# A change to a kernel

A Trainium2 kernel in raw Bass. Each change is traced through the code before it is run; then its result is given, and at the end why.

## The inputs

From the reference program:

~~~python
kernel_name = 'mk_seq_preln_d1_jaxref_r8_ae5e54'
~~~

The reference program's inputs, by name, type and shape:

~~~text
L0_attn_x: float32 [4, 512, 128]
L0_attn_Wd_q_w: float32 [128, 64]
L0_attn_Wd_q_b: float32 [64]
L0_attn_Wu_q_w: float32 [64, 128]
L0_attn_Wu_q_b: float32 [128]
L0_attn_Wq_r_w: float32 [64, 128]
L0_attn_Wq_r_b: float32 [128]
L0_attn_Wk_r_w: float32 [128, 128]
L0_attn_Wk_r_b: float32 [128]
L0_attn_Wd_kv_w: float32 [128, 64]
L0_attn_Wd_kv_b: float32 [64]
L0_attn_Wu_k_w: float32 [64, 128]
L0_attn_Wu_k_b: float32 [128]
L0_attn_Wu_v_w: float32 [64, 128]
L0_attn_Wu_v_b: float32 [128]
L0_attn_Wo_w: float32 [128, 128]
L0_attn_Wo_b: float32 [128]
L0_ffn_Wr: float32 [128, 64]
L0_ffn_br: float32 [64]
L0_ffn_Wup: float32 [64, 128, 32]
L0_ffn_bup: float32 [64, 32]
L0_ffn_Wgate: float32 [64, 128, 32]
L0_ffn_bgate: float32 [64, 32]
L0_ffn_Wdown: float32 [64, 32, 128]
L0_ffn_bdown: float32 [64, 128]
~~~

## The kernel

This version passes the check below.

~~~python
from contextlib import ExitStack
import concourse.bass as bass
from concourse import mybir
F32 = mybir.dt.float32
BF16 = mybir.dt.bfloat16
I32 = mybir.dt.int32
ALU = mybir.AluOpType
ACT = mybir.ActivationFunctionType
AX = mybir.AxisListType.X
P = 128
B, S, D = 4, 512, 128
NT = S // P
H, HD = 16, 8
LAT = 64
E, HE = 64, 32
GRP, TOPK = 64, 16
TOK = B * S
BUDGET = TOK // GRP * TOPK
HALF = TOK // 2
NB = HALF // GRP
NE = E * HE // P
EPT = P // HE
SCALE = 1.0 / float(H + LAT + LAT) ** 0.5
EPS = 1e-5
QROWS = 48
MROWS = 2
KST = QROWS + MROWS
NPRE, NPOST = 9, 7
NQ = 4
UQ = 2 * NT
NQUAD = B * NQ
ST_LAG = 22
PV_LAG = 5
PT = 8
SLOTS = 16 * NQUAD + ST_LAG + 2 * PV_LAG + 2
DIGITS = 8
WD, WKR, WKRS, WR, WO = 0, 128, 256, 384, 448
WUQ, WQR, WQRS = 0, 128, 256
WUK, WUV = 0, 128
CBD, CCQ, CAQ, CBQ, CCK, CAK, CBK, CUP, CGT = 0, 1, 2, 3, 4, 5, 6, 7, 23
KCOS, KSIN, KID, KTRI, KBLK, KH01, KPAIR, KPREV, KONE = 0, 512, 1024, 1152, 1280, 1408, 1536, 1664, 1792
KEND = 1920
def pre_base(b):
    return b * NPRE + max(b - 2, 0) * NPOST
def post_base(b):
    return min(b + 3, B) * NPRE + b * NPOST
def pre_slot(b, k):
    return 64 * (b - 1) + 2 + 3 * k if b else k - NPRE
POST_AT = [30, 33, 36, 39, 46, 49, 56]
def post_slot(b, k):
    return 64 * (b + 1) + POST_AT[k]
def nat_use(n):
    return n + max(0, (n + 13) // 16 - 1)
def mt_use(g):
    return min(16 * (g + 1) + 3, 16 * NQUAD) + g
def build(nc, x, wa, wb, cols, rows, wup, wgate, wdown, bdown, cst, selc, kdig, out):
    ctx = ExitStack()
    with ctx:
        def sb(name, shape, dt=F32):
            return ctx.enter_context(nc.sbuf_tensor(name, shape, dt))
        def sem(name):
            return ctx.enter_context(nc.semaphore(name))
        parts_dram = nc.dram_tensor("parts_dram", (B, 2, 2, 3 * 8, 8 * S), BF16, kind="Internal").ap()
        wa_s = sb("wa_s", [P, 576])
        wb_s = sb("wb_s", [P, 384])
        cols_s = sb("cols_s", [P, 39])
        rows_s = sb("rows_s", [P, 320])
        wup_s = sb("wup_s", [P, NE * P])
        wgate_s = sb("wgate_s", [P, NE * P])
        wdown_s = sb("wdown_s", [P, NE, P])
        bdown_s = sb("bdown_s", [E, P])
        cst_s = sb("cst_s", [P, KEND])
        selc_s = sb("selc_s", [96, 8 * P])
        sel_s = sb("sel_s", [96, 8 * P], BF16)
        kdig_s = sb("kdig_s", [P, DIGITS, 16], I32)
        ident = cst_s[:, KID:KID + P]
        identb = sb("identb", [P, P], BF16)
        cosT, sinT = cst_s[:, KCOS:KCOS + S], cst_s[:, KSIN:KSIN + S]
        xin = sb("xin", [P, B, NT, P])
        xbo = sb("xbo", [P, NT, P])
        stats = sb("stats", [P, NT, 6])
        mv = sb("mv", [P, NT, 2])
        rstd = sb("rstd", [P, NT])
        vare = sb("vare", [P, NT])
        half_neg = sb("half_neg", [P, NT])
        xn = sb("xn", [P, NT, P])
        xnT = sb("xnT", [P, S])
        ctT = sb("ctT", [P, S])
        rope = sb("rope", [P, 2, 3, S])
        parts = sb("parts", [P, 2, 3, S], BF16)
        qst = sb("qst", [P, 2, 8, S], BF16)
        kst = sb("kst", [P, 2, 8, S], BF16)
        vaug = sb("vaug", [P, 2, NT, H, 32])
        mx = sb("mx", [P, 2, NT, 4])
        mpart = sb("mpart", [P, 2, NT, MROWS, 4], BF16)
        mts = sb("mts", [4 * MROWS, 2, S], BF16)
        pt = sb("pt", [P, PT, 2, S])
        osb = sb("osb", [P, 2, S])
        rden = sb("rden", [P, 2, NT * 8])
        ot = sb("ot", [P, NT, P])
        otT = sb("otT", [P, NT, P])
        x2 = sb("x2", [P, B, NT, P])
        x2T = sb("x2T", [P, TOK])
        sc = sb("sc", [P, NT, E])
        srow = sb("srow", [P, 3, NT])
        scT = sb("scT", [P, HALF])
        pt_f = pt[:, :, :, :].rearrange("p a b t -> p (a b t)")
        ping = [pt_f[:, 0:HALF], pt_f[:, HALF:2 * HALF]]
        other = pt_f[:, 2 * HALF:3 * HALF]
        kst_f = kst[:, :, :, :].rearrange("p a h t -> p (a h t)")
        fsp = kst_f[:, 0:3 * HALF].rearrange("p (c t) -> p c t", c=3)
        msf = kst_f[0:E, 3 * HALF:3 * HALF + 2 * TOK].bitcast(F32)
        fs = qst[0:96, :, :, :].rearrange("p a h t -> p (a h t)")[:, 0:2 * TOK].rearrange("p (a t) -> p a t", a=2)
        gsum = sb("gsum", [P, NB])
        gmin = sb("gmin", [P, NB])
        cand = sb("cand", [P, 16], I32)
        ge = sb("ge", [P, 16, NB])
        cnt = sb("cnt", [P, 16])
        prefix = sb("prefix", [P, 1], I32)
        pick = sb("pick", [P, 16])
        gt = sb("gt", [P, NB])
        eq = sb("eq", [P, NB])
        gr = sb("gr", [P, 6, NB])
        one = sb("one", [P, 16])
        rt = sb("rt", [P, 40])
        trow = sb("trow", [1, 2 * P])
        rtok = sb("rtok", [P, B * NT])
        vaug_f = vaug[:, :, :, :, :].rearrange("p a k h c -> p (a k h c)").rearrange("p (n t) -> p n t", t=S)
        act_s, u_s, h_s, yT = vaug_f[:, 0:2], vaug_f[:, 2:4], vaug_f[:, 4:7], vaug_f[:, 7]
        y_s = sb("y_s", [P, 2, NT, P])
        bank = [ctx.enter_context(nc.psum_tensor(f"bank{i}", [P, 512], F32)) for i in range(2)]
        stp = ctx.enter_context(nc.psum_tensor("stp", [P, 2, 2, S], F32))
        obank = ctx.enter_context(nc.psum_tensor("obank", [P, S], F32))
        misc = ctx.enter_context(nc.psum_tensor("misc", [P, 512], F32))
        loaded_w = sem("loaded_w")
        loaded_x = [sem(f"loaded_x{b}") for b in range(B)]
        loaded_ffn = sem("loaded_ffn")
        consts_ready = sem("consts_ready")
        vzero = sem("vzero")
        misc_filled = sem("misc_filled")
        misc_free = sem("misc_free")
        xn_ready = sem("xn_ready")
        var_ready = sem("var_ready")
        rstd_ready = sem("rstd_ready")
        parts_ready = sem("parts_ready")
        parts_stored = [sem(f"parts_stored{b}") for b in range(B)]
        stacks_ready = [sem(f"stacks_ready{i}") for i in range(2)]
        nat_filled = sem("nat_filled")
        nat_free = sem("nat_free")
        mparts_ready = sem("mparts_ready")
        mrows_ready = [sem(f"mrows_ready{i}") for i in range(2)]
        st_filled = sem("st_filled")
        exp_done = sem("exp_done")
        pv_done = sem("pv_done")
        o_out = sem("o_out")
        xbo_ready = sem("xbo_ready")
        xn2_ready = sem("xn2_ready")
        logits_ready = sem("logits_ready")
        rexp_ready = sem("rexp_ready")
        sc_ready = sem("sc_ready")
        swap_in = sem("swap_in")
        swapped = sem("swapped")
        rmat_in = sem("rmat_in")
        rmat_out = sem("rmat_out")
        fsp_ready = sem("fsp_ready")
        fs_ready = sem("fs_ready")
        den_done = sem("den_done")
        up_filled = sem("up_filled")
        gate_filled = sem("gate_filled")
        mask_filled = sem("mask_filled")
        silu_done = sem("silu_done")
        u_done = sem("u_done")
        h_done = sem("h_done")
        down_done = sem("down_done")
        yT_ready = sem("yT_ready")
        yt_filled = sem("yt_filled")
        y_ready = sem("y_ready")
        stored = [sem("stored0"), sem("stored1")]
        dve_step = sem("dve_step")
        pool_step = sem("pool_step")
        block = ctx.enter_context(nc.Block())
        def h2(q, g1):
            return 4 * (q // 2) + 2 * g1 + q % 2
        @block.sync
        def _(sp):
            sp.dma_start(xin[:, 0], x[0].rearrange("(p i) d -> p i d", i=NT)).then_inc(loaded_x[0], 16)
            for dst, src in ((wa_s[:, :], wa), (wb_s[:, :], wb), (cols_s[:, :], cols),
                             (rows_s[:, :], rows[0].partition_broadcast(P)), (cst_s[:, :], cst)):
                sp.dma_start(dst, src).then_inc(loaded_w, 16)
            for b in range(1, B):
                sp.dma_start(xin[:, b], x[b].rearrange("(p i) d -> p i d", i=NT)).then_inc(loaded_x[b], 16)
            for dst, src in ((wup_s[:, :], wup), (wgate_s[:, :], wgate),
                             (wdown_s[:, :, :], wdown.rearrange("p (n d) -> p n d", n=NE)),
                             (bdown_s[:, :], bdown), (selc_s[:, :], selc),
                             (kdig_s[:, :, :], kdig.rearrange("p (s k) -> p s k", k=16))):
                sp.dma_start(dst, src).then_inc(loaded_ffn, 16)
            def stack(b):
                for a in range(2):
                    sp.wait_ge(parts_ready, 2 * b + a + 1)
                    for hp in range(2):
                        sp.dma_start(parts_dram[b, a, hp].rearrange("(c d) (h t) -> (d h) c t", c=3, h=8),
                                     parts[64 * hp:64 * hp + 64, a]).then_inc(parts_stored[b], 16)
                sp.wait_ge(parts_stored[b], 64)
                if b >= 2:
                    sp.wait_ge(st_filled, 32 * (b - 1))
                for hp in range(2):
                    for r0, reps in ((0, 3), (24, 2), (40, 1)):
                        src = parts_dram[b, 0, hp, 0:8 * reps]
                        r = 64 * hp + r0
                        sp.dma_start(qst[r:r + 8 * reps, b % 2], src.rearrange("r (h t) -> r h t", h=8))\
                          .then_inc(stacks_ready[b % 2], 16)
                    for c in range(6):
                        part = (0, 0, 0, 1, 1, 2)[c]
                        src = parts_dram[b, 1, hp, 8 * part:8 * part + 8]
                        r = 64 * hp + 8 * c
                        sp.dma_start(kst[r:r + 8, b % 2], src.rearrange("r (h t) -> r h t", h=8))\
                          .then_inc(stacks_ready[b % 2], 16)
            def mrows(g):
                b, q = divmod(g, NQ)
                sp.wait_ge(nat_free, mt_use(g) + 1)
                for p in range(MROWS):
                    for hp in range(2):
                        a = h2(q, 0)
                        r, m = 64 * hp + QROWS + p, 4 * p + 2 * hp
                        sp.dma_start(qst[r:r + 1, b % 2, a:a + 3:2, :], mts[m:m + 2, g % 2, :])\
                          .then_inc(mrows_ready[g % 2], 16)
            stack(0)
            for b in range(B):
                for q in range(NQ):
                    if q == 2 and b + 1 < B:
                        stack(b + 1)
                    mrows(NQ * b + q)
            sp.wait_ge(swap_in, 1)
            for k in range(2):
                sp.dma_start(other[64 * k:64 * k + 64, :], ping[1][64 - 64 * k:128 - 64 * k, :]).then_inc(swapped, 16)
            sp.wait_ge(fsp_ready, 3)
            for half in range(2):
                c = slice(half * HALF, half * HALF + HALF)
                sp.dma_start(msf[:, c], ping[0][64 * half:64 * half + 64, :]).then_inc(fs_ready, 16)
                for part in range(3):
                    for eg in range(2):
                        r = 64 * half + 32 * eg
                        sp.dma_start(fs[32 * part:32 * part + 32, eg, c], fsp[r:r + 32, part, :])\
                          .then_inc(fs_ready, 16)
            for blk in range(B):
                sp.wait_ge(y_ready, blk + 1)
                sp.dma_start(out[blk].rearrange("(p i) d -> p i d", i=NT), y_s[:, blk % 2])\
                  .then_inc(stored[blk % 2], 16)
            for k in range(2):
                sp.wait_ge(stored[k], 16 * B // 2)
        @block.gpsimd
        def _(pool):
            steps = [0]
            def link(ins):
                steps[0] += 1
                ins.then_inc(pool_step, 1)
                pool.wait_ge(pool_step, steps[0])
            def rsqrt(k):
                pool.wait_ge(var_ready, k + 1)
                pool.tensor_tensor(rstd[:, :], vare[:, :], half_neg[:, :], ALU.pow).then_inc(rstd_ready, 1)
            link(pool.memset(half_neg[:, :], -0.5))
            rsqrt(0)
            pool.memset(vaug[:, :, :, :, :], 0.0).then_inc(pool_step, 1)
            steps[0] += 1
            pool.memset(kst[:, :, :, :], 1.0).then_inc(vzero, 1)
            pool.wait_ge(pool_step, steps[0])
            v = vaug[:, :, :, :, :].rearrange("p a k (f j) c -> p (a k f) j c", j=2)
            for j in range(2):
                pool.memset(v[:, :, j, 16 * j + 8:16 * j + 9], 1.0).then_inc(vzero, 1)
            pool.wait_ge(loaded_w, 80)
            pool.tensor_copy(identb[:, :], ident).then_inc(consts_ready, 1)
            def split(b):
                for a in range(2):
                    pool.wait_ge(misc_free, pre_base(b) + 5 + 3 * a)
                    link(pool.tensor_tensor(rope[:, a, 2], rope[:, a, 2], rope[:, a, 1], ALU.add))
                    if b:
                        pool.wait_ge(parts_stored[b - 1], 64)
                    link(pool.tensor_copy(parts[:, a, 0], rope[:, a, 2]))
                    link(pool.tensor_tensor(rope[:, a, 1], rope[:, a, 2], parts[:, a, 0], ALU.subtract))
                    link(pool.tensor_copy(parts[:, a, 1], rope[:, a, 1]))
                    pool.tensor_tensor(parts[:, a, 2], rope[:, a, 1], parts[:, a, 1], ALU.subtract)\
                        .then_inc(parts_ready, 1)
            def residual(b):
                pool.wait_ge(loaded_x[b], 16)
                if b:
                    pool.wait_ge(misc_free, post_base(b - 1) + 4)
                pool.tensor_tensor(xbo[:, :, :], xin[:, b],
                                   rows_s[:, 128:256].unsqueeze(1).broadcast_to([P, NT, P]), ALU.add)\
                    .then_inc(xbo_ready, 1)
            k = 1
            for b in range(B + 2):
                if b < B:
                    if b:
                        rsqrt(k)
                        k += 1
                    split(b)
                if b == 0:
                    residual(0)
                if 2 <= b:
                    rsqrt(k)
                    k += 1
                    if b - 1 < B:
                        residual(b - 1)
            pool.wait_ge(loaded_ffn, 96)
            pool.tensor_copy(sel_s[:, :], selc_s[:, :]).then_inc(consts_ready, 1)
        @block.scalar
        def _(act):
            def pre_task(b, k):
                base = pre_base(b) + k + 1
                if k == 0:
                    act.wait_ge(misc_filled, base)
                    if b:
                        act.wait_ge(misc_free, base - 1)
                    nc.scalar.activation(xnT[:, :].rearrange("d (p i) -> d i p", i=NT),
                                         misc[:, :].rearrange("d (i p) -> d i p", i=NT), ACT.Copy)\
                        .then_inc(misc_free, 1)
                if k == 1:
                    act.wait_ge(misc_filled, base)
                    nc.scalar.activation(ctT[:, :], misc[:, :], ACT.Identity, bias=cols_s[:, CBD:CBD + 1])\
                        .then_inc(misc_free, 1)
            def post_task(b, k):
                base = post_base(b) + k + 1
                if k == 2:
                    act.wait_ge(misc_filled, base)
                    nc.scalar.activation(otT[:, :, :], misc[:, :], ACT.Copy).then_inc(misc_free, 1)
                if k == 4:
                    act.wait_ge(misc_filled, base)
                    nc.scalar.activation(x2T[:, S * b:S * b + S].rearrange("d (p i) -> d i p", i=NT),
                                         misc[:, :].rearrange("d (i p) -> d i p", i=NT), ACT.Copy)\
                        .then_inc(misc_free, 1)
                if k == 6:
                    half, c = b // 2, (b % 2) * S
                    act.wait_ge(misc_filled, base)
                    nc.scalar.activation(scT[64 * half:64 * half + 64, c:c + S],
                                         misc[64 * half:64 * half + 64, :], ACT.Copy).then_inc(misc_free, 1)
            def router_exp(b):
                act.wait_ge(logits_ready, b + 1)
                nc.scalar.activation(sc[:, :, :], sc[:, :, :], ACT.Exp).then_inc(rexp_ready, 1)
            def ffn_out(blk):
                act.wait_ge(down_done, NE * (blk + 1))
                if blk:
                    act.wait_ge(yt_filled, blk)
                nc.scalar.activation(yT, obank[:, :], ACT.Copy).then_inc(yT_ready, 1)
            act.wait_ge(loaded_w, 80)
            for k in range(2):
                pre_task(0, k)
            for n in range(SLOTS + 64):
                u = (n - ST_LAG) // 2
                if (n - ST_LAG) % 2 == 0 and 0 <= u < UQ * NQUAD:
                    act.wait_ge(st_filled, u + 1)
                    if u >= PT:
                        act.wait_ge(pv_done, (u - PT) // 2 + 1)
                    nc.scalar.activation(pt[:, u % PT], stp[:, u % 2], ACT.Exp, scale=SCALE)\
                        .then_inc(exp_done, 1)
                if (n - ST_LAG) % 2 == 0 and u % UQ == 2 and (u // UQ) % 2 == 0 and 0 < u // UQ <= NQUAD:
                    g = u // UQ - 1
                    s = (g % NQ) // 2
                    act.wait_ge(pv_done, NT * (g + 1))
                    if g >= NQ:
                        act.wait_ge(misc_filled, post_base(g // NQ - 1) + s + 1)
                    nc.scalar.activation(osb[:, s], obank[:, :], ACT.Copy).then_inc(o_out, 1)
                for b in range(1, B):
                    for k in range(2):
                        if n == pre_slot(b, k):
                            pre_task(b, k)
                for b in range(B):
                    for k in (2, 4, 6):
                        if n == post_slot(b, k):
                            post_task(b, k)
                    if n == post_slot(b, 5) + 2:
                        router_exp(b)
            act.wait_ge(loaded_ffn, 96)
            for t in range(B * NE):
                n = t % NE
                act.wait_ge(up_filled, t + 1)
                if t >= 2:
                    act.wait_ge(u_done, t - 1)
                nc.scalar.activation(act_s[:, t % 2], bank[t % 2][:, :], ACT.Silu,
                                     bias=cols_s[:, CUP + n:CUP + n + 1]).then_inc(silu_done, 1)
                if t % NE == 1 and t > NE:
                    ffn_out(t // NE - 1)
            ffn_out(B - 1)
        @block.tensor
        def _(pe):
            def tile_w(c):
                return wa_s[:, c:c + P]
            def pre_task(b, k):
                base = pre_base(b) + k
                if base:
                    pe.wait_ge(misc_free, base)
                if k == 0:
                    pe.wait_ge(xn_ready, b + 1)
                    for i in range(NT):
                        last = nc.tensor.transpose(misc[:, P * i:P * i + P], xn[:, i], ident)
                elif k == 1:
                    last = nc.tensor.matmul(misc[:, :], tile_w(WD), xnT[:, :], start=True, stop=True)
                elif k in (2, 3, 4):
                    c = (WQR, WQRS, WUQ)[k - 2]
                    last = nc.tensor.matmul(misc[:, :], wb_s[0:64, c:c + P], ctT[0:64, :], start=True, stop=True)
                elif k in (5, 6):
                    last = nc.tensor.matmul(misc[:, :], tile_w((WKR, WKRS)[k - 5]), xnT[:, :], start=True, stop=True)
                elif k == 7:
                    last = nc.tensor.matmul(misc[:, :], wb_s[64:128, WUK:WUK + P], ctT[64:128, :],
                                            start=True, stop=True)
                else:
                    for i in range(NT):
                        last = nc.tensor.matmul(misc[:, P * i:P * i + P], ctT[64:128, P * i:P * i + P],
                                                wb_s[64:128, WUV:WUV + P], start=True, stop=True)
                last.then_inc(misc_filled, 1)
            def post_task(b, k):
                pe.wait_ge(misc_free, post_base(b) + k)
                if k in (0, 1):
                    pe.wait_ge(o_out, 2 * b + k + 1)
                    for i in range(NT):
                        last = nc.tensor.transpose(misc[:, P * i:P * i + P], osb[:, k, i::NT], ident)
                elif k == 2:
                    for i in range(NT):
                        last = nc.tensor.transpose(misc[:, P * i:P * i + P], ot[:, i], ident)
                elif k == 3:
                    for i in range(NT):
                        last = nc.tensor.matmul(misc[:, P * i:P * i + P], otT[:, i], tile_w(WO), start=True, stop=True)
                elif k == 4:
                    pe.wait_ge(xn2_ready, b + 1)
                    for i in range(NT):
                        last = nc.tensor.transpose(misc[:, P * i:P * i + P], xn[:, i], ident)
                elif k == 5:
                    for i in range(NT):
                        c = S * b + P * i
                        last = nc.tensor.matmul(misc[:, E * i:E * i + E], x2T[:, c:c + P], wa_s[:, WR:WR + E],
                                                start=True, stop=True)
                else:
                    pe.wait_ge(sc_ready, b + 1)
                    half = b // 2
                    for i in range(NT):
                        last = nc.tensor.matmul(misc[64 * half:64 * half + 64, P * i:P * i + P], sc[:, i], ident,
                                                start=True, stop=True)
                last.then_inc(misc_filled, 1)
            def nat(n):
                g, i = divmod(n, 16)
                b, q = divmod(g, NQ)
                t, g1, hp = i // 4, i // 2 % 2, i % 2
                if i == 0 and q == 0:
                    pe.wait_ge(stacks_ready[b % 2], 16 * 18 * (b // 2 + 1))
                use = nat_use(n)
                if use >= 2:
                    pe.wait_ge(nat_free, use - 1)
                r, h = 64 * hp, h2(q, g1)
                nc.tensor.matmul(bank[use % 2][:, :], qst[r:r + QROWS, b % 2, h, P * t:P * t + P],
                                 kst[r:r + QROWS, b % 2, h, :], start=True, stop=True).then_inc(nat_filled, 1)
            def max_rows(g):
                use = mt_use(g)
                pe.wait_ge(nat_free, use - 1)
                pe.wait_ge(mparts_ready, g + 1)
                o = bank[use % 2][0:4 * MROWS, 0:S // 2].bitcast(BF16)
                for t in range(NT):
                    last = nc.tensor.transpose(o[:, P * t:P * t + P],
                                               mpart[:, g % 2, t].rearrange("p a b -> p (a b)"), identb[:, :])
                last.then_inc(nat_filled, 1)
            def scores(u):
                g, k = divmod(u, UQ)
                b, q = divmod(g, NQ)
                kt, g1 = divmod(k, 2)
                if k == 0:
                    pe.wait_ge(mrows_ready[g % 2], 16 * 2 * MROWS * (g // 2 + 1))
                if u >= 2:
                    pe.wait_ge(exp_done, u - 1)
                h = h2(q, g1)
                for hp in range(2):
                    r = 64 * hp
                    last = nc.tensor.matmul(stp[:, u % 2, hp], kst[r:r + KST, b % 2, h, P * kt:P * kt + P],
                                            qst[r:r + KST, b % 2, h, :], start=True, stop=True)
                last.then_inc(st_filled, 1)
            def weigh(v):
                g, kt = divmod(v, NT)
                b, q = divmod(g, NQ)
                j = q % 2
                pe.wait_ge(exp_done, 2 * v + 2)
                if kt == 0:
                    pe.wait_ge(misc_free, pre_base(b) + NPRE)
                if kt == 0 and j == 0 and g:
                    pe.wait_ge(o_out, g // 2)
                for hp in range(2):
                    for g1 in range(2):
                        c = 32 * (2 * hp + g1)
                        last = nc.tensor.matmul(obank[c:c + 32, :], vaug[:, b % 2, kt, 8 * hp + h2(q, g1)],
                                                pt[:, (2 * v + g1) % PT, hp], start=(j == 0 and kt == 0),
                                                stop=(j == 1 and kt == NT - 1), tile_position=(0, c))
                last.then_inc(pv_done, 1)
            pe.wait_ge(loaded_w, 80)
            pe.wait_ge(consts_ready, 1)
            for k in range(NPRE):
                pre_task(0, k)
            pe.wait_ge(vzero, 3)
            for n in range(SLOTS + 64):
                if n < 16 * NQUAD:
                    nat(n)
                if n >= 16 and n % 16 == 2 and n // 16 <= NQUAD:
                    max_rows(n // 16 - 1)
                if (n - ST_LAG) % 2 == 0 and n >= ST_LAG:
                    u = (n - ST_LAG) // 2
                    if u < UQ * NQUAD:
                        scores(u)
                    if u >= PV_LAG and (u - PV_LAG) % 4 == 0 and u - PV_LAG < UQ * NQUAD:
                        weigh((u - PV_LAG) // 2)
                        weigh((u - PV_LAG) // 2 + 1)
                for b in range(1, B):
                    for k in range(NPRE):
                        if n == pre_slot(b, k):
                            pre_task(b, k)
                for b in range(B):
                    for k in range(NPOST):
                        if n == post_slot(b, k):
                            post_task(b, k)
            def summed(k, jobs):
                pe.wait_ge(rmat_in, k + 1)
                for c, w, mat, rhs in jobs:
                    last = nc.tensor.matmul(misc[:, c:c + w], cst_s[:, mat:mat + P], rhs, start=True, stop=True)
                last.then_inc(rmat_out, 1)
            for s in range(DIGITS):
                summed(s, [(0, 16, KONE, cnt[:, :])])
            summed(DIGITS, [(0, 1, KONE, one[:, 0:1]), (1, NB, KTRI, eq[:, :]), (17, NB, KBLK, eq[:, :]),
                            (33, 1, KH01, one[:, 1:2])])
            pe.wait_ge(rmat_in, DIGITS + 2)
            nc.tensor.transpose(misc[0:1, 0:P], one[:, 4:5], ident).then_inc(rmat_out, 1)
            pe.wait_ge(rmat_in, DIGITS + 3)
            nc.tensor.transpose(misc[:, P:P + 1], trow[0:1, P:2 * P], ident[0:1, 0:1]).then_inc(rmat_out, 1)
            summed(DIGITS + 3, [(0, 2, KPAIR, one[:, 6:8]), (2, 1, KPREV, one[:, 8:9])])
            pe.wait_ge(fsp_ready, 3)
            for k in range(B // 2 * NT):
                c, i = S * (k // NT), k % NT
                last = nc.tensor.matmul(misc[:, k:k + 9:8], ping[0][:, c + i:c + S:NT],
                                        cst_s[:, KBLK:KBLK + 65:64], start=True, stop=True)
            last.then_inc(den_done, 1)
            pe.wait_ge(loaded_ffn, 96)
            pe.wait_ge(consts_ready, 2)
            pe.wait_ge(fs_ready, 16 * 14)
            def down(t):
                blk, n = divmod(t, NE)
                pe.wait_ge(h_done, t + 1)
                if n == 0:
                    if blk:
                        pe.wait_ge(yT_ready, blk)
                    nc.tensor.matmul(obank[:, :], bdown_s[:, :], msf[:, S * blk:S * blk + S], start=True, stop=False)
                nc.tensor.matmul(obank[:, :], wdown_s[:, n], h_s[:, t % 3], start=False, stop=n == NE - 1)\
                    .then_inc(down_done, 1)
            def back(blk):
                pe.wait_ge(yT_ready, blk + 1)
                pe.wait_ge(y_ready, blk + 0) if blk else pe.wait_ge(den_done, 1)
                for i in range(NT):
                    last = nc.tensor.transpose(misc[:, P * i:P * i + P], vaug_f[:, 7, i::NT], ident)
                last.then_inc(yt_filled, 1)
            for t in range(B * NE):
                blk, n = divmod(t, NE)
                xb = x2T[:, S * blk:S * blk + S]
                if t >= 2:
                    pe.wait_ge(silu_done, t - 1)
                nc.tensor.matmul(bank[t % 2][:, :], wup_s[:, P * n:P * n + P], xb, start=True, stop=True)\
                    .then_inc(up_filled, 1)
                if t >= 2:
                    pe.wait_ge(u_done, t - 1)
                nc.tensor.matmul(stp[:, 0, t % 2], wgate_s[:, P * n:P * n + P], xb, start=True, stop=True)\
                    .then_inc(gate_filled, 1)
                if t >= 2:
                    pe.wait_ge(h_done, t - 1)
                nc.tensor.matmul(stp[:, 1, t % 2], sel_s[:, P * (n % 8):P * (n % 8) + P],
                                 fs[:, n // 8, S * blk:S * blk + S], start=True, stop=True).then_inc(mask_filled, 1)
                if t >= 2:
                    down(t - 2)
                if n == 5 and blk:
                    back(blk - 1)
            down(B * NE - 2)
            down(B * NE - 1)
            back(B - 1)
        @block.vector
        def _(dve):
            steps = [0]
            V = nc.vector
            def link(ins):
                steps[0] += 1
                ins.then_inc(dve_step, 1)
                dve.wait_ge(dve_step, steps[0])
            def norm_stats(src):
                for i in range(NT):
                    last = V.bn_stats(stats[:, i], src[:, i])
                link(last)
                for i in range(NT):
                    last = V.bn_aggr(mv[:, i], stats[:, i])
                link(last)
                V.tensor_scalar(vare[:, :], mv[:, :, 1], EPS, None, ALU.add).then_inc(var_ready, 1)
            def norm_apply(src, k):
                dve.wait_ge(rstd_ready, k + 1)
                for i in range(NT):
                    last = V.tensor_scalar(xn[:, i], src[:, i], mv[:, i, 0:1], rstd[:, i:i + 1],
                                           ALU.subtract, ALU.mult)
                return last
            first_norm, second_norm = (0, 1, 2, 4), (3, 5, 6, 7)
            def pre_stats(b):
                dve.wait_ge(loaded_x[b], 16)
                norm_stats(xin[:, b])
            def pre_norm(b):
                norm_apply(xin[:, b], first_norm[b]).then_inc(xn_ready, 1)
            def pre_task(b, k):
                dve.wait_ge(misc_filled, pre_base(b) + k + 1)
                if k in (2, 3, 5, 6):
                    a, c = divmod(k - 2, 3)
                    if b:
                        dve.wait_ge(parts_ready, 2 * (b - 1) + a + 1)
                    col = ((CAQ, CBQ), (CAK, CBK))[a][c]
                    V.scalar_tensor_tensor(out=rope[:, a, c], in0=misc[:, :], scalar=cols_s[:, col:col + 1],
                                           in1=(cosT, sinT)[c], op0=ALU.add, op1=ALU.mult).then_inc(misc_free, 1)
                elif k in (4, 7):
                    a = (k - 4) // 3
                    col = (CCQ, CCK)[a]
                    dve.wait_ge(misc_free, pre_base(b) + k)
                    V.scalar_tensor_tensor(out=rope[:, a, 2], in0=misc[:, :], scalar=cols_s[:, col:col + 1],
                                           in1=rope[:, a, 0], op0=ALU.add, op1=ALU.add).then_inc(misc_free, 1)
                elif k == 8:
                    dve.wait_ge(vzero, 3)
                    if b >= 2:
                        dve.wait_ge(pv_done, NT * NQ * (b - 1))
                    m = misc[:, :].rearrange("p (k f j d) -> p (k f) j d", k=NT, j=2, d=HD)
                    bv = rows_s[:, 0:128].rearrange("p (f j d) -> p f j d", j=2, d=HD)
                    vv = vaug[:, b % 2].rearrange("p k (f j) c -> p k f j c", j=2)
                    mm = misc[:, :].rearrange("p (k f j d) -> p k f j d", k=NT, j=2, d=HD)
                    for j in range(2):
                        last = V.tensor_tensor(vv[:, :, :, j, 16 * j:16 * j + HD], mm[:, :, :, j, :],
                                               bv[:, :, j, :].unsqueeze(1).broadcast_to([P, NT, H // 2, HD]), ALU.add)
                        if j == 0:
                            link(last)
                    last.then_inc(misc_free, 1)
            def post_task(b, k):
                if k in (0, 1, 3, 5):
                    dve.wait_ge(misc_filled, post_base(b) + k + 1)
                if k in (0, 1):
                    m = misc[:, :].rearrange("p (r c) -> p r c", c=16)
                    link(V.reciprocal(rden[:, k], m[:, :, 8]))
                    V.tensor_tensor(ot[:, :, 64 * k:64 * k + 64].rearrange("p i (r d) -> p i r d", d=HD),
                                    misc[:, :].rearrange("p (i r c) -> p i r c", i=NT, c=16)[:, :, :, 0:HD],
                                    rden[:, k].rearrange("p (i r) -> p i r", i=NT)
                                    .unsqueeze(3).broadcast_to([P, NT, 8, HD]), ALU.mult).then_inc(misc_free, 1)
                elif k == 3:
                    dve.wait_ge(xbo_ready, b + 1)
                    V.tensor_tensor(x2[:, b], misc[:, :].rearrange("p (i d) -> p i d", d=P), xbo[:, :, :], ALU.add)\
                        .then_inc(misc_free, 1)
                    dve.wait_ge(misc_free, post_base(b) + k + 1)
                    norm_stats(x2[:, b])
                elif k == 5:
                    V.tensor_tensor(sc[:, :, :], misc[:, 0:NT * E].rearrange("p (i e) -> p i e", e=E),
                                    rows_s[:, 256:320].unsqueeze(1).broadcast_to([P, NT, E]), ALU.add)\
                        .then_inc(misc_free, 1)
                    dve.wait_ge(misc_free, post_base(b) + k + 1)
                    link(V.tensor_reduce(srow[:, 0], sc[:, :, :], AX, ALU.max))
                    V.tensor_tensor(sc[:, :, :], sc[:, :, :], srow[:, 0].unsqueeze(2).broadcast_to([P, NT, E]),
                                    ALU.subtract).then_inc(logits_ready, 1)
            def router_norm(b):
                dve.wait_ge(rexp_ready, b + 1)
                link(V.tensor_reduce(srow[:, 1], sc[:, :, :], AX, ALU.add))
                link(V.reciprocal(srow[:, 2], srow[:, 1]))
                V.tensor_tensor(sc[:, :, :], sc[:, :, :], srow[:, 2].unsqueeze(2).broadcast_to([P, NT, E]),
                                ALU.mult).then_inc(sc_ready, 1)
            def row_max(n):
                g, i = divmod(n, 16)
                t, c = i // 4, 2 * (i % 2) + i // 2 % 2
                use = nat_use(n)
                dve.wait_ge(nat_filled, use + 1)
                V.tensor_reduce(mx[:, g % 2, t, c:c + 1], bank[use % 2][:, :], AX, ALU.max).then_inc(nat_free, 1)
            def max_parts(g):
                dve.wait_ge(nat_free, nat_use(16 * g + 15) + 1)
                if g >= 2:
                    dve.wait_ge(nat_filled, mt_use(g - 2) + 1)
                m = mx[:, g % 2]
                link(V.tensor_scalar(mpart[:, g % 2, :, 0], m, -1.0, None, ALU.mult))
                V.scalar_tensor_tensor(out=mpart[:, g % 2, :, 1], in0=m, scalar=-1.0, in1=mpart[:, g % 2, :, 0],
                                       op0=ALU.mult, op1=ALU.subtract).then_inc(mparts_ready, 1)
            def max_rows(g):
                use = mt_use(g)
                dve.wait_ge(nat_filled, use + 1)
                if g >= 2:
                    dve.wait_ge(mrows_ready[g % 2], 32 * MROWS * (g // 2))
                V.tensor_copy(mts[:, g % 2, :], bank[use % 2][0:4 * MROWS, 0:S // 2].bitcast(BF16))\
                    .then_inc(nat_free, 1)
            pre_stats(0)
            pre_norm(0)
            dve.wait_ge(loaded_w, 80)
            for k in range(2, NPRE):
                pre_task(0, k)
            for n in range(SLOTS + 64):
                if n < 16 * NQUAD:
                    row_max(n)
                if n % 16 == 15 and n // 16 < NQUAD:
                    max_parts(n // 16)
                if n >= 16 and n % 16 == 2 and n // 16 <= NQUAD:
                    max_rows(n // 16 - 1)
                for b in range(1, B):
                    if n == pre_slot(b, 0) - 2:
                        pre_stats(b)
                    if n == pre_slot(b, 0) - 1:
                        pre_norm(b)
                    for k in range(2, NPRE):
                        if n == pre_slot(b, k):
                            pre_task(b, k)
                for b in range(B):
                    for k in range(NPOST):
                        if n == post_slot(b, k):
                            post_task(b, k)
                    if n == post_slot(b, 3) + 3:
                        norm_apply(x2[:, b], second_norm[b]).then_inc(xn2_ready, 1)
                    if n == post_slot(b, 5) + 4:
                        router_norm(b)
            dve.wait_ge(misc_free, post_base(B - 1) + NPOST)
            src, side = scT, 0
            def exchange(dst, top_d, low_d, top_s, low_s):
                V.tensor_tensor(top_d, top_s, low_s, ALU.max)
                link(V.tensor_tensor(low_d, top_s, low_s, ALU.min))
            m = 2
            while m <= HALF:
                dst = ping[side]
                s_, d_ = (t[:, :].rearrange("p (n m) -> p n m", m=m) for t in (src, dst))
                if m == 2:
                    exchange(dst, d_[:, :, 0:1], d_[:, :, 1:2], s_[:, :, 0:1], s_[:, :, 1:2])
                else:
                    exchange(dst, d_[:, :, 0:m // 2], d_[:, :, m - 1:m // 2 - 1:-1],
                             s_[:, :, 0:m // 2], s_[:, :, m - 1:m // 2 - 1:-1])
                src, side = dst, 1 - side
                k = m // 4
                while k >= 1:
                    dst = ping[side]
                    s_, d_ = (t[:, :].rearrange("p (n a k) -> p n a k", a=2, k=k) for t in (src, dst))
                    exchange(dst, d_[:, :, 0], d_[:, :, 1], s_[:, :, 0], s_[:, :, 1])
                    src, side = dst, 1 - side
                    k //= 2
                m *= 2
            if src is ping[0]:
                link(V.tensor_copy(ping[1][:, :], ping[0][:, :]))
            V.engine_nop().then_inc(swap_in, 1)
            dve.wait_ge(swapped, 32)
            V.tensor_tensor(ping[0][0:64, :], ping[1][0:64, :], other[0:64, ::-1], ALU.max)
            link(V.tensor_tensor(ping[0][64:128, :], other[64:128, :], ping[1][64:128, ::-1], ALU.min))
            src, side = ping[0], 1
            k = HALF // 2
            while k >= GRP:
                dst = ping[side]
                s_, d_ = (t[:, :].rearrange("p (n a k) -> p n a k", a=2, k=k) for t in (src, dst))
                exchange(dst, d_[:, :, 0], d_[:, :, 1], s_[:, :, 0], s_[:, :, 1])
                src, side = dst, 1 - side
                k //= 2
            blocks = src[:, :].rearrange("p (n k) -> p n k", k=GRP)
            V.tensor_reduce(gsum[:, :], blocks, AX, ALU.add)
            V.tensor_reduce(gmin[:, :], blocks, AX, ALU.min)
            link(V.memset(prefix[:, :], 0))
            dve.wait_ge(loaded_ffn, 96)
            asks = [0]
            def ask():
                asks[0] += 1
                V.engine_nop().then_inc(rmat_in, 1)
                dve.wait_ge(rmat_out, asks[0])
            for s in range(DIGITS):
                link(V.tensor_tensor(cand[:, :], kdig_s[:, s], prefix[:, :].broadcast_to([P, 16]), ALU.bitwise_or))
                link(V.tensor_tensor(ge[:, :, :], gsum[:, :].unsqueeze(1).broadcast_to([P, 16, NB]),
                                     cand[:, :].bitcast(F32).unsqueeze(2).broadcast_to([P, 16, NB]), ALU.is_ge))
                link(V.tensor_reduce(cnt[:, :], ge[:, :, :], AX, ALU.add))
                ask()
                link(V.scalar_tensor_tensor(out=pick[:, :], in0=misc[:, 0:16], scalar=float(BUDGET),
                                            in1=cand[:, :].bitcast(F32), op0=ALU.is_ge, op1=ALU.mult))
                link(V.tensor_reduce(prefix[:, :].bitcast(F32), pick[:, :], AX, ALU.max))
            least = prefix[:, :].bitcast(F32)
            V.tensor_scalar(gt[:, :], gsum[:, :], least, None, ALU.is_gt, ALU.add, accum_out=one[:, 0:1])
            link(V.tensor_scalar(eq[:, :], gsum[:, :], least, None, ALU.is_equal, ALU.add, accum_out=one[:, 1:2]))
            ask()
            link(V.tensor_copy(rt[:, 0:34], misc[:, 0:34]))
            V.tensor_scalar(one[:, 2:3], rt[:, 0:1], -1.0, float(BUDGET), ALU.mult, ALU.add)
            link(V.tensor_tensor_scan(gr[:, 0], rt[:, 17:33], rt[:, 17:33], 0.0, ALU.add, ALU.max))
            link(V.scalar_tensor_tensor(out=gr[:, 1], in0=gr[:, 0], scalar=rt[:, 33:34], in1=rt[:, 1:17],
                                        op0=ALU.add, op1=ALU.add))
            link(V.tensor_tensor(gr[:, 2], gr[:, 1], rt[:, 17:33], ALU.subtract))
            link(V.scalar_tensor_tensor(out=gr[:, 3], in0=gr[:, 2], scalar=one[:, 2:3], in1=eq[:, :],
                                        op0=ALU.is_lt, op1=ALU.mult))
            link(V.tensor_tensor(gr[:, 4], gr[:, 3], gt[:, :], ALU.add))
            V.tensor_reduce(one[:, 7:8], gr[:, 4], AX, ALU.add)
            link(V.tensor_scalar(gr[:, 5], gr[:, 4], -3.0, 3.0, ALU.mult, ALU.add))
            link(V.tensor_tensor(gr[:, 0], gr[:, 5], gmin[:, :], ALU.max))
            link(V.tensor_reduce(one[:, 4:5], gr[:, 0], AX, ALU.min))
            ask()
            link(V.tensor_copy(trow[:, 0:P], misc[0:1, 0:P]))
            for k in range(2):
                last = V.tensor_tensor(trow[:, P + E * k:P + E * k + E], trow[:, 0:E], trow[:, E:P], ALU.min)
            link(last)
            ask()
            link(V.tensor_copy(one[:, 5:6], misc[:, P:P + 1]))
            V.tensor_scalar(ping[0][:, :], scT[:, :], one[:, 5:6], None, ALU.is_gt, ALU.add, accum_out=one[:, 6:7])
            link(V.tensor_scalar(ping[1][:, :], scT[:, :], one[:, 5:6], None, ALU.is_equal, ALU.add,
                                 accum_out=one[:, 8:9]))
            ask()
            link(V.tensor_copy(rt[:, 0:3], misc[:, 0:3]))
            link(V.scalar_tensor_tensor(out=one[:, 9:10], in0=rt[:, 1:2], scalar=float(GRP), in1=rt[:, 0:1],
                                        op0=ALU.mult, op1=ALU.subtract))
            link(V.tensor_tensor(one[:, 10:11], one[:, 9:10], rt[:, 2:3], ALU.subtract))
            link(V.tensor_tensor_scan(other[:, :], ping[1][:, :], ping[1][:, :], 0.0, ALU.add, ALU.max))
            link(V.scalar_tensor_tensor(out=other[:, :], in0=other[:, :], scalar=one[:, 10:11], in1=ping[1][:, :],
                                        op0=ALU.is_le, op1=ALU.mult))
            link(V.tensor_tensor(ping[0][:, :], ping[0][:, :], other[:, :], ALU.add))
            link(V.tensor_tensor(ping[0][:, :], ping[0][:, :], scT[:, :], ALU.mult))
            V.engine_nop().then_inc(fsp_ready, 1)
            link(V.tensor_copy(fsp[:, 0], ping[0][:, :]))
            link(V.tensor_tensor(ping[1][:, :], ping[0][:, :], fsp[:, 0], ALU.subtract))
            link(V.tensor_copy(fsp[:, 1], ping[1][:, :]))
            V.engine_nop().then_inc(fsp_ready, 1)
            V.tensor_tensor(fsp[:, 2], ping[1][:, :], fsp[:, 1], ALU.subtract).then_inc(fsp_ready, 1)
            dve.wait_ge(den_done, 1)
            link(V.tensor_scalar(rtok[:, :], misc[:, 0:NT * B], 1e-6, None, ALU.add))
            link(V.reciprocal(rtok[:, :], rtok[:, :]))
            def finish(blk):
                dve.wait_ge(yt_filled, blk + 1)
                if blk >= 2:
                    dve.wait_ge(stored[blk % 2], 16 * (blk // 2))
                for i in range(NT):
                    k = NT * blk + i
                    last = V.scalar_tensor_tensor(out=y_s[:, blk % 2, i], in0=misc[:, P * i:P * i + P],
                                                  scalar=rtok[:, k:k + 1], in1=x2[:, blk, i],
                                                  op0=ALU.mult, op1=ALU.add)
                last.then_inc(y_ready, 1)
            for t in range(B * NE):
                blk, n = divmod(t, NE)
                dve.wait_ge(gate_filled, t + 1)
                dve.wait_ge(silu_done, t + 1)
                if t >= 2:
                    dve.wait_ge(h_done, t - 1)
                V.scalar_tensor_tensor(out=u_s[:, t % 2], in0=stp[:, 0, t % 2], scalar=cols_s[:, CGT + n:CGT + n + 1],
                                       in1=act_s[:, t % 2], op0=ALU.add, op1=ALU.mult).then_inc(u_done, 1)
                dve.wait_ge(mask_filled, t + 1)
                dve.wait_ge(u_done, t + 1)
                if t >= 3:
                    dve.wait_ge(down_done, t - 2)
                V.tensor_tensor(h_s[:, t % 3], stp[:, 1, t % 2], u_s[:, t % 2], ALU.mult).then_inc(h_done, 1)
                if n == 6 and blk:
                    finish(blk - 1)
            finish(B - 1)
    return nc
def kernel(**inputs):
    import numpy as np
    import concourse.bacc as bacc
    from concourse.bass_utils import run_bass_kernel_spmd as run
    f = {k: np.asarray(v) for k, v in inputs.items()}
    a = {k[8:]: v for k, v in f.items() if k.startswith("L0_attn_")}
    m = {k[7:]: v for k, v in f.items() if k.startswith("L0_ffn_")}
    order = np.arange(D).reshape(2, 8, HD).transpose(0, 2, 1).reshape(-1)
    swap = order ^ 1
    worder = np.arange(D).reshape(2, 2, 2, 2, HD).transpose(1, 0, 2, 3, 4).reshape(-1)
    wa = np.concatenate([a["Wd_q_w"], a["Wd_kv_w"], a["Wk_r_w"][:, order], a["Wk_r_w"][:, swap],
                         m["Wr"], a["Wo_w"][worder]], axis=1)
    wb = np.concatenate([np.concatenate([a["Wu_q_w"][:, order], a["Wq_r_w"][:, order], a["Wq_r_w"][:, swap]], axis=1),
                         np.concatenate([a["Wu_k_w"][:, order], a["Wu_v_w"], np.zeros((LAT, D), np.float32)], axis=1)])
    cols = np.concatenate([np.concatenate([a["Wd_q_b"], a["Wd_kv_b"]])[:, None],
                           a["Wu_q_b"][order][:, None], a["Wq_r_b"][order][:, None], a["Wq_r_b"][swap][:, None],
                           a["Wu_k_b"][order][:, None], a["Wk_r_b"][order][:, None], a["Wk_r_b"][swap][:, None],
                           m["bup"].reshape(NE, P).T, m["bgate"].reshape(NE, P).T], axis=1)
    rows = np.concatenate([a["Wu_v_b"], a["Wo_b"], m["br"]])[None]
    wup = m["Wup"].transpose(1, 0, 2).reshape(D, E * HE)
    wgate = m["Wgate"].transpose(1, 0, 2).reshape(D, E * HE)
    wdown = m["Wdown"].reshape(NE, P, D).transpose(1, 0, 2).reshape(P, NE * D)
    one = np.float32(1)
    ids = np.arange(D // 2, dtype=np.float32)
    theta = np.power(np.float32(10000.0), np.float32(-2.0) * ids) / np.float32(D // 2)
    angle = np.arange(S, dtype=np.float32)[:, None] * theta[None, :]
    cos, sin = np.cos(angle).T, np.sin(angle).T
    sign = np.where(order % 2 == 0, -one, one)[:, None]
    p = np.arange(P)
    half, ex = p // E, p % E
    same = half[:, None] == half[None, :]
    cst = np.concatenate([
        cos[order // 2], sin[order // 2] * sign, np.eye(P, dtype=np.float32),
        (same & (ex[:, None] < ex[None, :])), same, (half[:, None] < half[None, :]),
        (ex[:, None] == ex[None, :]), (ex[:, None] == ex[None, :]) & (half[:, None] < half[None, :]),
        np.ones((P, P))], axis=1).astype(np.float32)
    selc = np.zeros((3, 32, 8, EPT, HE), np.float32)
    for n in range(8):
        for e in range(EPT):
            selc[:, EPT * n + e, n, e, :] = 1
    selc = selc.reshape(96, 8 * P)
    kdig = np.array([[k << (4 * (DIGITS - 1 - s)) for k in range(8 if s == 0 else 16)] + [0] * (8 if s == 0 else 0)
                     for s in range(DIGITS)], np.int32)
    kdig = np.broadcast_to(kdig.reshape(1, -1), (P, DIGITS * 16))
    arrays = dict(x=f["L0_attn_x"], wa=wa, wb=wb, cols=cols, rows=rows, wup=wup, wgate=wgate, wdown=wdown,
                  bdown=m["bdown"], cst=cst, selc=selc, kdig=kdig)
    arrays = {k: np.ascontiguousarray(v) for k, v in arrays.items()}
    nc = bacc.Bacc("TRN2", target_bir_lowering=False, num_devices=1)
    args = [nc.dram_tensor(k, v.shape, mybir.dt.from_np(v.dtype), kind="ExternalInput").ap() for k, v in arrays.items()]
    out = nc.dram_tensor("out", (B, S, D), F32, kind="ExternalOutput").ap()
    build(nc, *args, out)
    r = run(nc, [arrays], core_ids=[0])
    return r.results[0]["out"]
~~~

## The check

Each version is built for the chip and then run in the instruction-level simulator with its race detector on. The run must end, and the outputs must be finite and agree with the reference within bounds. A version can fail by a data race, a semaphore race, a deadlock, NaN or inf, wrong values, a read of memory that it has not written, or a refusal by the build. The simulator fills memory that was never written with NaN and refuses most reads of bytes that still belong to an earlier tile.

## Change 1, to the kernel above

~~~diff
--- before.py
+++ after.py
@@ -29,7 +29,7 @@
 NQ = 4
 UQ = 2 * NT
 NQUAD = B * NQ
-ST_LAG = 22
+ST_LAG = 28
 PV_LAG = 5
 PT = 8
 SLOTS = 16 * NQUAD + ST_LAG + 2 * PV_LAG + 2
@@ -45,14 +45,14 @@
 def post_base(b):
     return min(b + 3, B) * NPRE + b * NPOST
 def pre_slot(b, k):
-    return 64 * (b - 1) + 2 + 3 * k if b else k - NPRE
-POST_AT = [30, 33, 36, 39, 46, 49, 56]
+    return 64 * (b - 1) + 8 + 3 * k if b else k - NPRE
+POST_AT = [34, 37, 40, 43, 51, 54, 61]
 def post_slot(b, k):
     return 64 * (b + 1) + POST_AT[k]
 def nat_use(n):
-    return n + max(0, (n + 13) // 16 - 1)
+    return n + max(0, (n + 12) // 16 - 1)
 def mt_use(g):
-    return min(16 * (g + 1) + 3, 16 * NQUAD) + g
+    return min(16 * (g + 1) + 4, 16 * NQUAD) + g
 def build(nc, x, wa, wb, cols, rows, wup, wgate, wdown, bdown, cst, selc, kdig, out):
     ctx = ExitStack()
     with ctx:
@@ -494,7 +494,7 @@
             for n in range(SLOTS + 64):
                 if n < 16 * NQUAD:
                     nat(n)
-                if n >= 16 and n % 16 == 2 and n // 16 <= NQUAD:
+                if n >= 16 and n % 16 == 3 and n // 16 <= NQUAD:
                     max_rows(n // 16 - 1)
                 if (n - ST_LAG) % 2 == 0 and n >= ST_LAG:
                     u = (n - ST_LAG) // 2
@@ -689,7 +689,7 @@
                     row_max(n)
                 if n % 16 == 15 and n // 16 < NQUAD:
                     max_parts(n // 16)
-                if n >= 16 and n % 16 == 2 and n // 16 <= NQUAD:
+                if n >= 16 and n % 16 == 3 and n // 16 <= NQUAD:
                     max_rows(n // 16 - 1)
                 for b in range(1, B):
                     if n == pre_slot(b, 0) - 2:
~~~

### Trace

1. Hunks in order.
- ST_LAG 22→28: shifts scores, exp, weigh and o_out by six slots; SLOTS becomes 256+28+10+2 = 296.
- `pre_slot` 2→8 and POST_AT → [34,37,40,43,51,54,61]: slots of `misc` tasks on PE, ACT and DVE.
- `nat_use` 13→12 and `mt_use` +3→+4: use numbers of `bank[0..1]`, `nat_filled`, `nat_free`.
- PE `max_rows` at n%16==3 instead of 2.
- DVE `max_rows` the same.

2. Do the use numbers still count PE's issue order? In slot n, PE runs `nat(n)` and then `max_rows(n // 16 - 1)`. Before `max_rows(0)` at n=19 there are nats 0..19, which is 20; mt_use(0) = 16+4+0 = 20. nat_use(19) = 19+max(0, 31//16-1) = 19; nat_use(20) = 20+(32//16-1) = 21. No gap and no repeat. Middle, g=7 at n=131: 132 nats and 7 transposes give 139; mt_use(7) = 132+7 = 139, nat_use(131) = 131+(143//16-1) = 138, nat_use(132) = 132+8 = 140. End: nat_use(255) = 255+(267//16-1) = 270; `max_rows(15)` at n=259 has min(260,256)+15 = 271. The numbering is gapless.

3. DVE runs `row_max(n)`, `max_parts`, then `max_rows` in the same slots, so `nat_free` rises in use order. PE waits `nat_free, use - 1`, meaning use-2, the same bank, was evacuated. The parity `use % 2` comes from the same functions on both engines. Bank conflicts are closed by these waits.

4. Does the later `max_rows` still precede its consumers? `scores(8g)` stands at n = 28+16g; `max_rows(g)` at 16g+19, nine slots earlier (g=15: 268 against 259). `mpart[:, g % 2]` is rewritten by `max_parts(g+2)` at 16g+47, which waits `nat_filled, mt_use(g - 2) + 1`. `mts` is guarded by `mrows_ready[g % 2], 32 * MROWS * (g // 2)`, so mrows(g-2) is complete at 64 per earlier use. The next increments of that semaphore cannot start until DVE has passed this wait, so no different group of DMAs can meet it.

5. `misc` order. Fixed bases demand pre0, pre1, pre2, post0, pre3, post1, post2, post3. Slots: pre1 8..32; pre2 72..96; post0 98..125; pre3 136..160; post1 162..189; post2 226..253; post3 290..317. The order holds, with the tightest gaps 96→98 and 160→162. The bases match too: post_base(0)=27, pre_base(3)=34, post_base(1)=43. Loops run to 359, so 317 is reached, as are the last exp at n=282, the last weigh at 286 and the last o_out at 288.

6. Can post0 wait for an o_out that cannot come? ACT's o_out for g=4b+1 falls at u=32b+18, n=64(b+1)+0; for g=4b+3 at u=32b+34, n=64(b+1)+32. Post k=0 is at +34 and k=1 at +37. Each o_out waits pv_done 4(g+1), met by weighs at u=8g+9, one u before. Overwriting osb later waits for `misc_filled` post_base(b)+s+1: for g=5, ACT n=128 against PE n=98. No cycle.

7. Vaug reuse: DVE `pre_task(2,8)` at n=96 waits pv_done 16. Weigh v=15 is issued at u=33, n=94, before PE's own pre_task at 96. For b=3, pv_done 32 comes at u=65, n=158, against 160. Only two slots apart, but PE reaches weigh first, and its exp_done 32 needs ACT only up to n=90. The wait keeps the data safe; the order avoids a hang.

8. Can SP stall the loop? It runs `stack(b+1)` before `mrows(4b+2)`.
- stack(1) needs pre1 k=7 at slot 29; scores of g=2 are at 60, nat of batch 1 at 64.
- stack(2) needs st_filled 32 (u=31, n=90) and pre2 k=7 at 93; scores of g=6 are at 124, nat(128) next.
- stack(3) needs st_filled 64 (n=154) and k=7 at 157; scores of g=10 are at 188, nat(192) next.

DVE's blocking points are later as well: max_rows(8) at 147 needs mrows(6), max_rows(12) at 211 needs mrows(10). The producers all stand earlier on their queues. `st_filled, 32 * (b - 1)` also covers overwriting of qst and kst, because the nats of that batch precede its scores on PE, whose matmuls complete in program order according to the Trainium skill's TensorE page.

9. Norm sharing. DVE stats order: pre1 n=6, pre2 n=70, post0 n=107 (apply 110), pre3 n=134 (apply 135), post1 n=171 (apply 174), then 235 and 299. That matches first_norm (0,1,2,4) and second_norm (3,5,6,7). Pool serves rsqrt(1), split(1), rsqrt(2), split(2), rsqrt(3), residual(1), rsqrt(4), split(3), rsqrt(5). Before DVE's wait at 110, Pool needs pre2 k=7 (93) and parts_stored[1]; before 174 it needs pre3 k=7 (157) and parts_stored[2], posted in stack(2). Both are earlier.

10. Is xn overwritten while PE reads it? pre_norm(3) at 135 follows DVE's post_task(0,5) at 118, whose `misc_filled` wait implies that post k=4's transposes ended. post0's apply at 110 follows DVE's waits for pre2's later tasks. Ordered.

11. Router: post k=5 at +54, router_exp +56, router_norm +58, PE k=6 at +61 waiting sc_ready. The next batch's write of sc waits for a later misc_filled. After the loop, DVE waits `misc_free, post_base(B - 1) + NPOST`, so ACT's scT copies and all use of pt are over before the sort reuses pt.

12. pt and stp distances are functions of u and unchanged: exp u waits pv_done (u-8)//2+1 (u=12 needs 3, weigh 2 issued at u=9). No shape or allocation changes.

13. Weighing: the re-timing renumbers consistently on both engines and in SP, and all handshakes keep producers ahead. The riskiest place is pre_task(b,8) beside the last weigh of batch b-2, closed by `dve.wait_ge(pv_done, NT * NQ * (b - 1))` with PE at 94 before 96. No fault was found; the version is expected to pass.

Verdict before the run: it passes the check (chance of passing: 96 in 100).

### Result

The version passed the check.

## Why change 1 passed

A near version deadlocked:

~~~text
DeadlockException: Deadlock detected!
simulate(): machine quiescent with 48 timeline(s) still parked — deadlock:
  core 0 I-143: parked on SemWait { wait: SyncWait { sync_type: semaphore, id: 121, ant_name: Some("nat_free"), wait_mode: sem_ge_imm, wait_value: Some(106), wait_reg: None }, receive_overhead_ns: 0 }
  core 0 I-1530: parked on SemWait { wait: SyncWait { sync_type: semaphore, id: 121, ant_name: Some("nat_free"), wait_mode: sem_ge_imm, wait_value: Some(97), wait_reg: None }, receive_overhead_ns: 29 }
[cut]
~~~

From that version to this one:

~~~diff
--- before.py
+++ after.py
@@ -46,6 +46,6 @@
     return min(b + 3, B) * NPRE + b * NPOST
 def pre_slot(b, k):
-    return 64 * (b - 1) + 2 + 3 * k if b else k - NPRE
-POST_AT = [33, 36, 39, 42, 50, 53, 60]
+    return 64 * (b - 1) + 8 + 3 * k if b else k - NPRE
+POST_AT = [34, 37, 40, 43, 51, 54, 61]
 def post_slot(b, k):
     return 64 * (b + 1) + POST_AT[k]
~~~

The place nearest to breaking is V of batch 2. DVE's `pre_task(2, 8)` blocks on `dve.wait_ge(pv_done, NT * NQ * (b - 1))`, that is 16. PE supplies the sixteenth increment with `weigh(15)` at u=33, which is slot 28+66=94. The line `return 64 * (b - 1) + 8 + 3 * k if b else k - NPRE` puts the task in slot 96, so PE reaches the weigh first.

In the near version, with the same ST_LAG of 28, `+ 2` puts the task in slot 90. DVE then stops after `row_max(90)`: `nat_use(90)` is 95, so `nat_free` stands at 96. PE may issue nats 91 and 92 (waits 95 and 96), but `nat(93)` has use 98 and waits for 97. That is the value in I-1530's message, so it is likely this wait. Slot 94 is never reached and `pv_done` never becomes 16. The wait for 106 fits SP in `mrows(5)`: `mt_use(5)` is 100+5=105.

In the kernel before the change, ST_LAG 22 put the weigh in slot 88, ahead of slot 90. The deciding rule comes from the code: each engine runs its stream in order, so a blocking wait must not stand ahead of work its producer needs. POST_AT moves by one slot with it; its first slot for batch 0 goes from 97 to 98, after the stall.

The trace in hindsight. Step 7 decided it: it set `weigh(15)` in slot 94 against the task in slot 96, and 158 against 160 for batch 3. Both recount. Step 13 named the same pair as the riskiest place, and the near version's stall fits that order reversed. The slot numbers of steps 5, 6, 8 and 9 and the use numbers of step 2 recount as written. The pass settles the doubts about cycles through SP, Pool and ACT in steps 6, 8 and 9, as far as the simulator goes; a run on a chip is not run.

To carry over. When a change moves the lag of one pipeline stage in a slot-scheduled kernel, recompute for every blocking wait the slot of the increment that meets it, and check that the producing engine can reach that slot while the waiting engine is stopped.
